# A change to a kernel

A Trainium2 kernel in Tile for eight cores. Each change is traced through the code before it is run; then its result is given, and at the end why.

## The inputs

From the reference program:

~~~python
kernel_name = 'mk_adj_preln_d4_adj_r2_ac5eaf'
~~~

The reference program's inputs, by name, type and shape, before any split over the cores:

~~~text
x: bfloat16 [128, 128, 128]
adj: bfloat16 [128, 128]
L0_gnn_Wg0: bfloat16 [128, 128]
L0_gnn_bg0: bfloat16 [128]
L0_gnn_Wg1: bfloat16 [128, 128]
L0_gnn_bg1: bfloat16 [128]
L0_gnn_Wih: bfloat16 [4, 512, 128]
L0_gnn_Whh: bfloat16 [4, 512, 128]
L0_gnn_bih: bfloat16 [4, 512]
L0_gnn_bhh: bfloat16 [4, 512]
L1_gnn_W1: bfloat16 [128, 128]
L1_gnn_b1: bfloat16 [128]
L1_gnn_W2: bfloat16 [128, 128]
L1_gnn_b2: bfloat16 [128]
L2_gnn_W1: bfloat16 [256, 128]
L2_gnn_b1: bfloat16 [256]
L2_gnn_g1: bfloat16 [256]
L2_gnn_be1: bfloat16 [256]
L2_gnn_W2: bfloat16 [128, 256]
L2_gnn_b2: bfloat16 [128]
L2_gnn_g2: bfloat16 [128]
L2_gnn_be2: bfloat16 [128]
L3_gnn_W1: bfloat16 [128, 256]
L3_gnn_W2: bfloat16 [256, 512]
L3_gnn_W3: bfloat16 [512, 128]
~~~

## The kernel

This version passes the check below. Parts that the changes do not touch are left out, as marked.

~~~python
import numpy as np
from concourse import mybir
F32=mybir.dt.float32; BF16=mybir.dt.bfloat16; I32=mybir.dt.int32
A=mybir.AluOpType; AF=mybir.ActivationFunctionType; AX=mybir.AxisListType
N=128
SC=4.0
F=64
J=16
LAG=2
SHAPES={"cols":([N,64],F32),"lam":([N,F],F32),"SG":([N,64],F32),"e":([N,N+1],F32),"IE":([N,2,N],F32),"BM":([N,2,N],F32),
    "PH":([N,16,2,18],F32),"ST":([N,2,8,2],F32),"Ncf":([N,F],F32),"Nc":([N,F+1],BF16),"iotab":([N,N],BF16),
    "Xn":([N,64],F32),"RS":([N,64],F32),"half":([N,8],F32),
    "lf_W0":([1,2,16],F32),"lf_W1":([1,2,16],F32),"lf_TH":([1,2,16],F32),"lf_FL":([1,1],F32)}
class Eig:
    def __init__(s, tc, pool, psum, adj):
        nc=s.nc=tc.nc; s.tc=tc; s.pool=pool; s.psum=psum
        s.held={}
        def T(n,sh=[N,N],d=F32):
            if n in s.held: return s.held[n]
            t=s.pool.tile(sh,d,name=n)
            return t
        s.T=T
        s.I=T("I"); s.shift=T("shift"); s.iota=T("iota"); s.pts=T("pts",[N,F])
        s.adjb=T("adjb",[N,N],BF16)
        nc.sync.dma_start(s.adjb[:],adj[:,:])
        pl=nc.gpsimd; v=nc.vector
        s.fz=T("fz",[N,512],BF16); v.memset(s.fz[:],0.0)
        rel=T("rel"); fl=dict(allow_small_or_imprecise_dtypes=True)
        pl.iota(rel[:],[[1,N]],base=0,channel_multiplier=-1,**fl)
        v.tensor_scalar(s.I[:],rel[:],0.0,None,A.is_equal)
        s.Ib=T("Ib",[N,N],BF16); v.tensor_scalar(s.Ib[:],rel[:],0.0,None,A.is_equal)
        pl.iota(s.pts[:],[[1,F]],base=0,channel_multiplier=F,**fl)
        pl.iota(s.iota[:],[[1,N]],base=0,channel_multiplier=0,**fl)
        s.pix=T("pix",[N,2]); pl.iota(s.pix[:],[[0,2]],base=0,channel_multiplier=1,**fl)
        v.tensor_scalar(s.shift[:],rel[:],1.0,None,A.is_equal)
    def filler(s,n):
        ft=s.P('fil')
        for a in n: s.mm(ft[:,0:a],s.Ib[:],s.fz[:,0:a])
    def hold(s,names):
        for n in names:
            sh,d=SHAPES.get(n,([N,N],F32)); s.held[n]=s.pool.tile(sh,d,name=n)
    def P(s,tag,n=N):
        return s.psum.tile([N,512],F32,name=tag,tag=tag)
    def mm(s,out,l,r,start=True,stop=True): s.nc.tensor.matmul(out,l,r,start=start,stop=stop)
    def bc(s,ap): return ap.broadcast_to([N,N])
    def setup(s):
        nc=s.nc; v=nc.vector; T=s.T
        s.a=T("a"); v.tensor_copy(s.a[:],s.adjb[:])
        s.filler([512]*9)
        pt=s.P("psA"); nc.tensor.transpose(pt[:,0:N],s.a[:],s.I[:])
        s.filler([512]*5)
        s.at=T("at"); v.tensor_copy(s.at[:],pt[:,0:N])
        c=s.c=T("cols",[N,64]); v.memset(c[:],0.0)
        v.reduce_sum(c[:,0:1],s.a[:],axis=AX.X); v.reduce_sum(c[:,1:2],s.at[:],axis=AX.X)
        jk=s.jk=T("jk")
        v.scalar_tensor_tensor(jk[:],s.a[:],1.0,s.I[:],A.mult,A.mult,accum_out=c[:,2:3])
        deg=c[:,3:4]
        v.tensor_tensor(deg,c[:,0:1],c[:,1:2],A.add); v.tensor_tensor(deg,deg,c[:,2:3],A.subtract)
        v.tensor_scalar(c[:,4:5],deg,1e-30,None,A.max)
        nc.scalar.activation(c[:,5:6],c[:,4:5],AF.Sqrt)
        v.reciprocal(c[:,6:7],c[:,5:6])
        v.tensor_tensor(c[:,9:10],c[:,6:7],c[:,6:7],A.mult); v.tensor_scalar(c[:,9:10],c[:,9:10],c[:,4:5],-0.5,A.mult,A.mult)
        v.scalar_tensor_tensor(c[:,6:7],c[:,9:10],1.5,c[:,6:7],A.add,A.mult)
        v.tensor_scalar(c[:,7:8],deg,0.0,None,A.is_gt)
        di=c[:,8:9]; v.tensor_tensor(di,c[:,6:7],c[:,7:8],A.mult)
        ps=s.P("psB"); s.mm(ps[:,0:N],s.bc(di),s.I[:])
        t=T("As");
        v.tensor_tensor(t[:],s.a[:],s.at[:],A.add)
        v.tensor_scalar(jk[:],s.I[:],deg,2.0,A.mult,A.mult)
        v.tensor_tensor(t[:],jk[:],t[:],A.subtract)
        v.tensor_scalar(t[:],t[:],di,0.5*SC,A.mult,A.mult)
        v.tensor_tensor(t[:],t[:],ps[:,0:N],A.mult)
        v.scalar_tensor_tensor(t[:],s.I[:],-SC,t[:],A.mult,A.add)
        s.As=t
        v.tensor_reduce(c[:,10:11],t[:],AX.X,A.add,apply_absolute_value=True)
        v.scalar_tensor_tensor(jk[:],t[:],1.0,s.I[:],A.mult,A.mult,accum_out=c[:,11:12])
        v.tensor_reduce(c[:,12:13],c[:,11:12],AX.X,A.add,apply_absolute_value=True)
        v.tensor_tensor(c[:,12:13],c[:,10:11],c[:,12:13],A.subtract)
        v.tensor_tensor(c[:,13:14],c[:,11:12],c[:,12:13],A.add)
        v.tensor_tensor(c[:,14:15],c[:,11:12],c[:,12:13],A.subtract)
        ps=s.P("psC"); s.mm(ps[:,0:N],s.bc(c[:,13:14]),s.I[:]); s.mm(ps[:,N:2*N],s.bc(c[:,14:15]),s.I[:])
        v.tensor_reduce(c[:,15:16],ps[:,0:N],AX.X,A.max)
        v.tensor_reduce(c[:,16:17],ps[:,N:2*N],AX.X,A.min)
        v.tensor_tensor(c[:,17:18],c[:,15:16],c[:,16:17],A.subtract)
        v.tensor_scalar(c[:,18:19],c[:,17:18],1.002/(N*F),None,A.mult)
        s.h=c[:,18:19]
        v.tensor_scalar(c[:,19:20],c[:,17:18],-0.001,None,A.mult)
        v.tensor_tensor(c[:,20:21],c[:,16:17],c[:,19:20],A.add); s.lo=c[:,20:21]
        s.lam=T("lam",[N,F]); v.tensor_scalar(s.lam[:],s.pts[:],s.h,s.lo,A.mult,A.add)
    def lanczos(s, steps=N, sturm=True, fill=None, burst=8, hook=None):
        nc=s.nc; v=nc.vector; T=s.T; tc=s.tc; ac=nc.scalar
        X=s.X=T("X"); R=s.R=T("R"); N2=s.N2=T("N2"); gam=s.gam=T("gam"); e2=s.e2=T("e2"); s.ne2=T("ne2")
        W2=128 if sturm else 1
        fill=((),(),(),(512,384),(256,)) if sturm else (((384,),(384,),(128,),(512,512,512)) if hook else ((256,),(256,),(256,),(512,384)))
        BT=T("BT"); sm=T("lsm",[N,16]); jk=T("ljk")
# ... lines 96 to 100 left out
        def filler(n):
            for a in n: s.mm(ft[:,0:a],Ib[:],fz[:,0:a])
# ... lines 103 to 110 left out
        def st_u(k):
            pk=p[k%3]
            if k%32==0 and k>0:
                pm=p[(k+2)%3]
                v.tensor_tensor(pm[:],pm[:],psc2[:],A.mult)
                v.tensor_tensor(pk[:],pk[:],psc2[:],A.mult)
            v.scalar_tensor_tensor(us[k%2][:],s.lam[:],gam[:,k:k+1],pk[:],A.subtract,A.mult)
            if k>0: ac.activation(v1[k%2][:],p[(k+2)%3][:],AF.Copy,scale=e2[:,k:k+1])
# ... lines 119 to 132 left out
        def st_c(k):
            ch=k//8; sg=sgn[ch%2]
            (v if ch==15 else nc.gpsimd).tensor_tensor(prod[:],sg[:,0:8*F],sg[:,F:9*F],A.mult)
        def st_m(k):
            ch=k//8
            for j in range(8): s.mm(cnt[:,0:F],Ib[:],prod[:,j*F:(j+1)*F],start=(ch==0 and j==0),stop=(ch==15 and j==7))
        STADD=v
        with tc.manual_schedule(engines={mybir.EngineType.PE,mybir.EngineType.DVE}):
          for k in range(steps):
            x=X[:,k:k+1]; r=R[:,k:k+1]; n2=N2[:,k:k+1]; resc=k%8==7; o=8*(k%2)
# ... lines 143 to 185 left out
    def neg(s,steps): s.nc.vector.tensor_scalar(s.ne2[:,0:steps],s.e2[:,0:steps],-1.0,None,A.mult)
    def counts(s):
        s.nc.vector.tensor_copy(s.T("Ncf",[N,F])[:],s.cntps[:,0:F])
    def bprep(s):
        nc=s.nc; v=nc.vector; T=s.T
        s.Nc=T("Nc",[N,F+1],BF16); v.tensor_copy(s.Nc[:,F:F+1],s.pix[:,0:1])
        s.iotab=T("iotab",[N,N],BF16); nc.gpsimd.tensor_copy(s.iotab[:],s.iota[:])
    def bins(s):
        nc=s.nc; v=nc.vector; T=s.T; c=s.c
# ... lines 195 to 199 left out
        H=T("bH",[N,N],BF16)
# ... lines 201 to 207 left out
    def vprep(s):
# ... lines 209 to 216 left out
        S=s.S=8; L=s.L=16
# ... lines 218 to 220 left out
    def vecs(s):
        nc=s.nc; v=nc.vector; T=s.T; c=s.c; S=s.S; L=s.L; PH=s.PH; ST=s.ST; e=s.e
        D=T("D"); v.tensor_scalar(D[:],s.gam[:],s.l0,-1.0,A.subtract,A.mult)
        C=T("C",[N,2,N])
# ... lines 225 to 232 left out
        M=T("vM",[N,2*S,2,2]); mx=T("vmx",[N,2*S]);
        v.tensor_reduce(mx[:],PH[:,:,:,L:L+2],AX.XY,A.max,apply_absolute_value=True)
        v.reciprocal(mx[:],mx[:])
        v.tensor_tensor(M[:],PH[:,:,:,L+1:L-1:-1],mx[:].unsqueeze(2).unsqueeze(3).broadcast_to([N,2*S,2,2]),A.mult)
# ... lines 237 to 247 left out
        R=T("vR",[N,2,N]); Rv=R[:].rearrange("p d (s l) -> p (d s) l",l=L)
# ... lines 249 to 273 left out
        QT=s.QT=T("QT"); v.tensor_copy(QT[:],xt[:,0:N])
# ... lines 275 to 278 left out
        ZT=T("ZT"); v.tensor_copy(ZT[:],pz[:,0:N])
# ... lines 280 to 282 left out
    def gaps(s,lam,it):
        nc=s.nc; v=nc.vector
        LR=s.LR=s.T("LR%d"%it); W=s.W=s.T("Wg%d"%it)
        pc=s.P("fil"); s.mm(pc[:,0:N],s.bc(lam),s.I[:])
        nc.scalar.copy(LR[:],pc[:,0:N])
        v.scalar_tensor_tensor(W[:],LR[:],lam,s.I[:],A.subtract,A.add)
        v.reciprocal(W[:],W[:])
        nc.gpsimd.tensor_tensor(W[:],W[:],s.I[:],A.subtract)
    def refine(s,it):
# ... lines 292 to 310 left out
        if it==0: s.gaps(c[:,38:39],1)
    def raw(s,pack):
        nc=s.nc; v=nc.vector; c=s.c; T=s.T
        qt=s.QT
        sel=T("sel",[N,4])
        for i,cc in enumerate((64,32,16)): nc.gpsimd.tensor_tensor(sel[:,i:i+1],s.I[:,cc-1:cc],s.I[:,cc:cc+1],A.add)
        nc.gpsimd.tensor_copy(sel[:,3:4],s.I[:,0:1])
        ps=s.P("psD"); s.mm(ps[:,0:4],qt[:],sel[:])
# ... lines 319 to 325 left out
        m=T("smk",[N,4])
        for i,cc in ((0,64),(1,32),(2,16)):
            v.tensor_scalar(w[:,4+i:5+i],sq[:,i:i+1],s.ne2[:,cc:cc+1],-1.0/1.136e-13,A.mult,A.mult)
        v.tensor_scalar(m[:,0:3],w[:,4:7],w[:,2:3],None,A.is_gt); v.memset(m[:,3:4],1.0)
        v.tensor_scalar(w[:,8:11],m[:,0:3],-1.0,1.0,A.mult,A.add)
# ... lines 331 to 338 left out
        v.tensor_scalar(sq[:,3:4],sq[:,3:4],-1.0,None,A.add)
        v.tensor_tensor(pack[:,N:N+4],sq[:],m[:],A.mult)
        v.tensor_copy(pack[:,0:N],s.UT[:])
class Tracker:
    def __init__(s,e):
        s.e=e; nc=s.nc=e.nc; v=nc.vector; T=e.T
        s.G=T("G"); s.Xn=T("Xn",[N,64]); s.RS=T("RS",[N,64]); s.trk=T("trk",[N,16*8]); s.half=T("half",[N,1])
        v.tensor_copy(s.G[:],e.I[:]); v.memset(e.SG[:],0.0); v.memset(s.half[:],0.5); v.memset(e.SG[:,0:1],1.0); v.memset(s.trk[:,0:1],-2e-6)
    def pe(s,k):
        k-=1
        if k<1: return
        s.pg=s.e.P("x5"); s.e.mm(s.pg[:,0:N-k],s.e.bc(s.Xn[:,k:k+1]),s.G[:,k:])
    def a(s,k):
# ... lines 352 to 357 left out
        G=s.G; q=s.Xn[:,k:k+1]; m=N-k; pg=s.pg; al=pg[:,0:1]
        t=s.trk[:,16*(k%8):16*(k%8)+16]; tl=s.trk[:,16*((k-1)%8):16*((k-1)%8)+1]
        v.tensor_scalar(t[:,1:2],al,tl,2.0,A.is_ge,A.mult)
        v.tensor_scalar(t[:,2:3],t[:,1:2],-1.0,None,A.add)
        v.tensor_scalar(e.SG[:,k:k+1],t[:,1:2],-1.0,1.0,A.mult,A.add)
        v.tensor_scalar(t[:,0:1],t[:,1:2],2e-6,-2e-6,A.mult,A.add)
        v.tensor_scalar(t[:,3:4],al,t[:,2:3],1.0,A.mult,A.add)
        v.scalar_tensor_tensor(t[:,5:6],G[:,k:k+1],t[:,2:3],q,A.mult,A.add)
    def b(s,k):
        e=s.e; v=s.nc.vector; k-=1
        if k<1: return
        G=s.G; m=N-k; t=s.trk[:,16*(k%8):16*(k%8)+16]; pg=s.pg
        v.reciprocal(t[:,4:5],t[:,3:4])
        v.tensor_scalar(t[:,6:7],t[:,5:6],t[:,4:5],-1.0,A.mult,A.mult)
        v.scalar_tensor_tensor(G[:,k+1:],pg[:,1:m],t[:,6:7],G[:,k+1:],A.mult,A.add)
class Leaf:
    n=16; ITERS=30
    fresh=True
    def __init__(s,e): s.e=e; s.nc=e.nc; s.T=e.T
    def again(s): s.fresh=True
    def prep(s):
        e=s.e; nc=s.nc; v=nc.vector; T=s.T; n=s.n
        d=s.d=T("lf_d",[N,n]); b=s.b=T("lf_b",[N,n]); c=s.c=T("lf_c",[N,16])
        s.ne=e.ne2
        nc.scalar.activation(b[:],e.ne2[:,1:n+1],AF.Sqrt,scale=-1.0)
        v.tensor_scalar(d[:],e.gam[:,0:n],SC,None,A.add)
        v.tensor_tensor(d[:,n-1:n],d[:,n-1:n],b[:,n-1:n],A.subtract)
        lam=T("lf_lam",[N,F]); v.tensor_scalar(lam[:],e.lam[:],SC,None,A.add)
        p=[T("lf_p%d"%i,[N,F]) for i in range(3)]; u=T("lf_u",[N,F])
        sg=T("lf_sg",[N,(n+1)*F],BF16)
        v.memset(p[2][:],0.0); v.memset(p[0][:],1.0); v.memset(sg[:,0:F],1.0)
        for k in range(n):
            pk=p[k%3]; pm=p[(k+2)%3]; pn=p[(k+1)%3]
            v.scalar_tensor_tensor(u[:],lam[:],d[:,k:k+1],pk[:],A.subtract,A.mult)
            v.scalar_tensor_tensor(pn[:],pm[:],s.ne[:,k:k+1],u[:],A.mult,A.add)
            nc.scalar.activation(sg[:,(k+1)*F:(k+2)*F],pn[:],AF.Sign)
        pr=T("lf_pr",[N,n*F],BF16)
        v.tensor_tensor(pr[:],sg[:,0:n*F],sg[:,F:(n+1)*F],A.mult)
        ct=T("lf_ct",[N,F]); v.tensor_reduce(ct[:],pr[:].rearrange("p (a f) -> p f a",f=F),AX.X,A.add)
        le=T("lf_le",[N,n]); tmp=T("lf_tmp",[N,F])
        for j in range(n):
            v.tensor_scalar(tmp[:],ct[:],float(2*j-n),0.0,A.is_le,A.add,accum_out=le[:,j:j+1])
        on=T("lf_on",[N,1]); v.memset(on[:],1.0)
        ps=e.P("psA"); s.e.mm(ps[0:n,0:1],le[:],on[:])
        th=s.th=T("lf_th",[n,1])
        v.tensor_scalar(th[:],ps[0:n,0:1],-0.5,e.h[0:n,:],A.add,A.mult)
        v.tensor_scalar(th[:],th[:],e.lo[0:n,:],SC,A.add,A.add)
        s.th0=T("lf_th0",[n,1]); v.tensor_copy(s.th0[:],th[:]); s.le=le
        for it in range(2): s.twist(it)
        z=s.z; I=e.I[0:n,0:n]
        s.W=[T("lf_W%d"%i,[1,2,n]) for i in range(2)]; s.TH=T("lf_TH",[1,2,n])
        ps=e.P("psB")
        e.mm(ps[0:1,0:n],z[:,n-1:n],I); e.mm(ps[0:1,n:2*n],z[:,0:1],I); e.mm(ps[0:1,2*n:3*n],th[:],I); e.mm(ps[0:1,3*n:4*n],th[:],I)
        v.tensor_copy(s.W[0][:].rearrange("p a b -> p (a b)"),ps[0:1,0:2*n]); v.tensor_copy(s.TH[:].rearrange("p a b -> p (a b)"),ps[0:1,2*n:4*n])
        s.FL=T("lf_FL",[1,1]); v.memset(s.FL[:],1.0)
    def twist(s,it):
        e=s.e; nc=s.nc; v=nc.vector; n=s.n
        if it==0:
            for nm in ("D","qf","qb","rf","rb","g","g2","zf","zb","z","aU","bD"): setattr(s,nm,s.T("lf_"+nm+"_",[n,n]))
            v.memset(s.aU[:,n-1:n],0.0); v.memset(s.bD[:,0:1],0.0)
        D,qf,qb,rf,rb,g,g2,zf,zb,z,aU,bD=(getattr(s,k)[:] for k in ("D","qf","qb","rf","rb","g","g2","zf","zb","z","aU","bD"))
# ... lines 419 to 427 left out
        v.tensor_scalar(g2,g,-1.0,None,A.mult); v.tensor_tensor(g2,g,g2,A.max)
        v.scalar_tensor_tensor(g2,e.iota[0:n,0:n],1e-9,g2,A.mult,A.add)
        v.tensor_reduce(c[:,0:1],g2,AX.X,A.min)
        v.tensor_scalar(g2,g2,c[:,0:1],None,A.is_equal)
        v.scalar_tensor_tensor(g,g,1.0,g2,A.mult,A.mult,accum_out=c[:,1:2])
# ... lines 433 to 437 left out
        v.scalar_tensor_tensor(g,z,1.0,z,A.mult,A.mult,accum_out=c[:,2:3])
# ... lines 439 to 443 left out
    def iterate(s,it,pool=False):
        nc=s.nc; v=nc.vector; n=s.n
        if s.fresh:
            s.fresh=False
            s.SQ=s.T("lf_SQ",[1,4,n]); s.S=s.T("lf_S",[1,64]); s.V=s.T("lf_V",[1,10,n])
        SQ=s.SQ; S=s.S; V=s.V; W=s.W[it%2]; Wo=s.W[(it+1)%2]; TH=s.TH; th=TH[:,0,:]
        o=32*(it%2); sc=lambda i,j=1: S[:,o+i:o+i+j]
        w=W[:,0,:]; vv=V[:,0,:]; a=sc(6); d1=sc(7)
        v.tensor_tensor(SQ[:,0:2,:],W[:],W[:],A.mult)
        v.tensor_reduce(sc(25),w,AX.X,A.max,apply_absolute_value=True)
        v.tensor_tensor(SQ[:,2:4,:],SQ[:,0:2,:],TH[:],A.mult)
        v.tensor_reduce(sc(20),SQ[:,0,:],AX.X,A.max)
        v.tensor_reduce(sc(0,4),SQ[:],AX.X,A.add)
        v.reciprocal(sc(4,2),sc(0,2))
        v.reciprocal(sc(26),sc(25))
        v.tensor_tensor(sc(6,2),sc(2,2),sc(4,2),A.mult)
        v.scalar_tensor_tensor(vv,th,a,w,A.subtract,A.mult)
        v.tensor_scalar(V[:,6,:],SQ[:,0,:],sc(20),None,A.is_lt)
        v.tensor_tensor(sc(24),d1,a,A.subtract)
        v.scalar_tensor_tensor(V[:,1,:],vv,1.0,vv,A.mult,A.mult,accum_out=sc(8))
        v.tensor_scalar(sc(8),sc(8),1e-36,None,A.max)
        v.scalar_tensor_tensor(V[:,2,:],V[:,1,:],1.0,th,A.mult,A.mult,accum_out=sc(9))
        v.reciprocal(sc(10),sc(8))
        v.scalar_tensor_tensor(V[:,8,:],V[:,1,:],sc(4),V[:,6,:],A.mult,A.mult,accum_out=sc(14))
        v.tensor_tensor(sc(11),sc(8),sc(4),A.mult)
        v.tensor_tensor(sc(12),sc(9),sc(10),A.mult)
        v.tensor_scalar(sc(16),sc(11),4.0,None,A.mult)
        v.tensor_tensor(sc(15),sc(12),a,A.subtract)
        v.scalar_tensor_tensor(sc(13),sc(12),float(np.float32(5.9604645e-8)**2),a,A.mult,A.mult)
        v.tensor_tensor(sc(18),sc(15),sc(15),A.mult)
        v.tensor_tensor(sc(14),sc(14),sc(13),A.is_le)
        if pool:
            nc.gpsimd.memset(sc(17),0.5)
            nc.gpsimd.tensor_tensor(sc(18),sc(18),sc(16),A.add); nc.gpsimd.tensor_tensor(sc(17),sc(18),sc(17),A.pow)
        else: nc.scalar.activation(sc(17),sc(18),AF.Sqrt,bias=sc(16))
        v.tensor_scalar(sc(19),sc(15),0.0,0.5,A.is_ge,A.subtract)
        v.scalar_tensor_tensor(sc(21),sc(15),-1.0,sc(15),A.mult,A.max)
        v.tensor_scalar(sc(22),sc(14),-1e8,1e8,A.mult,A.add)
        v.scalar_tensor_tensor(sc(19),sc(16),sc(22),sc(19),A.mult,A.mult)
        v.tensor_tensor(sc(21),sc(17),sc(21),A.add)
        v.tensor_scalar(V[:,2,:],th,a,sc(22),A.subtract,A.mult)
        v.tensor_scalar(V[:,8,:],vv,sc(14),1e8,A.mult,A.mult)
        v.reciprocal(sc(23),sc(21))
        v.scalar_tensor_tensor(V[:,8,:],w,sc(22),V[:,8,:],A.mult,A.add)
        v.tensor_scalar(V[:,6,:],V[:,6,:],sc(22),1.0,A.max,A.min)
        v.scalar_tensor_tensor(V[:,3,:],sc(19).broadcast_to([1,n]),sc(23),V[:,2,:],A.mult,A.add)
        v.tensor_scalar(sc(28),sc(14),1e-8,None,A.add)
        v.scalar_tensor_tensor(V[:,3,:],V[:,3,:],0.0,V[:,3,:],A.is_equal,A.add)
        v.scalar_tensor_tensor(V[:,8,:],V[:,8,:],sc(26),V[:,6,:],A.mult,A.mult)
        v.reciprocal(V[:,7,:],V[:,3,:])
        v.scalar_tensor_tensor(V[:,9,:],W[:,1,:],sc(28),V[:,6,:],A.mult,A.mult)
        v.tensor_tensor(Wo[:,0,:],V[:,7,:],V[:,8,:],A.mult)
        v.tensor_tensor(Wo[:,1,:],V[:,9,:],V[:,3,:],A.mult)
        v.tensor_tensor(sc(23),sc(19),sc(23),A.mult)
        v.scalar_tensor_tensor(sc(24),sc(24),sc(22),sc(23),A.mult,A.add)
        v.tensor_scalar(sc(24),sc(24),0.0,-2.0,A.is_gt,A.mult)
        v.scalar_tensor_tensor(s.FL[:],sc(24),1.0,s.FL[:],A.add,A.mult)
    def finish(s,pack):
        e=s.e; nc=s.nc
        on=s.T("lf_o1",[1,N]); nc.vector.memset(on[:],1.0)
        ps=e.P("psC"); e.mm(ps[:,0:1],on[:],s.FL[:])
        nc.vector.tensor_copy(pack[:,N+7:N+8],ps[:,0:1])
import concourse.bass as bass
from concourse.replica_groups import get_cc_xor_peer_info
from concourse.kernels.custom_comms.mesh import tile_mesh_alltoall_device
RG=[list(range(8))]
B=16
s_end=object(); ST1=1; ST3=2
class Net:
    def __init__(s, tc, pool, psum, ins, e):
        s.nc=tc.nc; s.tc=tc; s.pool=pool; s.psum=psum; s.ins=ins; s.e=e; s.i=0; s.evi=0
        s.tags=["n0","n1"]; s.evm=None; s.keep={}; s.pat="va"
    def T(s,n,sh,d=BF16):
        if n in s.keep: return s.keep[n]
        return s.pool.tile(sh,d,name=n)
    def hold(s,n,sh,d=BF16): s.keep[n]=s.pool.tile(sh,d,name=n)
    def np(s,d=F32):
        t=s.tags[s.i%len(s.tags)]; s.i+=1
        return s.psum.tile([N,512] if d==F32 else [N,1024],d,name=t,tag=t)
    def mm(s,out,l,r,start=True,stop=True): s.nc.tensor.matmul(out,l,r,start=start,stop=stop)
    def ev(s,out,in_,relu=False,bias=None,eng=None):
        nc=s.nc
        eng=eng or s.evm
        if eng is None:
            eng=s.pat[s.evi%len(s.pat)]; s.evi+=1
        if eng=="a":
            nc.scalar.activation(out,in_,AF.Relu if relu else AF.Identity,bias=bias if bias is not None else 0.0)
        elif relu:
            if bias is None: nc.vector.tensor_scalar(out,in_,0.0,None,A.max)
            else: nc.vector.tensor_scalar(out,in_,bias,0.0,A.add,A.max)
        elif bias is not None: nc.vector.tensor_scalar(out,in_,bias,None,A.add)
        else: nc.vector.tensor_copy(out,in_)
    def w(s,n,sh,src):
        t=s.T("w_"+n,sh); s.nc.sync.dma_start(t[:],src); return t
    def load0(s):
        nc=s.nc; ins=s.ins; T=s.T
        dq=nc.sync.dma_start
        s.xb=T("xb",[N,NL,N]); x=ins["x"].rearrange("b t d -> t b d")
        dq(s.xb[:,0:B,:],x[:,bass.ds(s.pid*B,B),:])
        for j in range(3): dq(s.xb[:,B+4*j:B+4*j+4,:],x[:,bass.ds((s.pid&3)*4+(80+16*j),4),:])
        w=s.w
        s.wih=w("wih",[N,16,N],ins["L0_gnn_Wih"].rearrange("p (g u) h -> u (p g) h",u=N))
# ... lines 546 to 553 left out
    def load1(s):
        ins=s.ins; T=s.T; w=s.w; dq=s.nc.sync.dma_start
        s.L1W1=w("l1w1",[N,N],ins["L1_gnn_W1"][:,:]); s.L1W2=w("l1w2",[N,N],ins["L1_gnn_W2"][:,:])
        s.vec=T("vec",[8,N])
        for j,nm in enumerate(("L1_gnn_b1","L2_gnn_g2","L2_gnn_be2")):
            dq(s.vec[j:j+1,:],ins[nm][None,:])
        dq(s.vec[3:5,:],ins["L2_gnn_g1"].rearrange("(a u) -> a u",u=N))
        dq(s.vec[5:7,:],ins["L2_gnn_be1"].rearrange("(a u) -> a u",u=N))
# ... lines 562 to 587 left out
    def prep1(s):
        nc=s.nc; v=nc.vector; T=s.T; e=s.e; Ib=e.Ib
        nc.gpsimd.memset(s.keep["ones1"][:],1.0); s.ones1=s.keep["ones1"]
        vf=T("vf",[8,N],F32); v.tensor_copy(vf[0:7,:],s.vec[0:7,:])
        ps=s.np(); nc.tensor.transpose(ps[:,0:7],vf[0:7,:],e.I[0:7,0:7])
        s.vc=T("vc",[N,8],F32); s.ev(s.vc[:,0:7],ps[:,0:7])
        s.w1T=T("w1T",[N,2,N]); s.w2T=T("w2T",[N,2,N])
        pt=s.np(BF16)
        for a in range(2):
            nc.tensor.transpose(pt[:,a*N:(a+1)*N],s.L2W1[:,a,:],Ib[:])
            nc.tensor.transpose(pt[:,(2+a)*N:(3+a)*N],s.L2W2[:,a*N:(a+1)*N],Ib[:])
        s.ev(s.w1T[:].rearrange("a b c -> a (b c)"),pt[:,0:256]); s.ev(s.w2T[:].rearrange("a b c -> a (b c)"),pt[:,256:512])
        c=e.c
        d=T("dg2",[N,4],F32)
        v.tensor_scalar(d[:,0:1],c[:,3:4],1.0,None,A.add)
        nc.scalar.activation(d[:,1:2],d[:,0:1],AF.Sqrt); v.reciprocal(d[:,2:3],d[:,1:2])
        ps=s.np(); s.mm(ps[:,0:N],d[:,2:3].broadcast_to([N,N]),e.I[:])
        ah=T("ahf",[N,N],F32); nc.gpsimd.tensor_tensor(ah[:],e.at[:],e.I[:],A.add)
        nc.gpsimd.tensor_scalar(ah[:],ah[:],d[:,2:3],0.0,A.mult,A.add)
        s.ahT=T("ahT",[N,N]); v.tensor_tensor(s.ahT[:],ah[:],ps[:,0:N],A.mult)
        s.wtT=T("wtT",[N,N]); nc.gpsimd.tensor_tensor(s.wtT[:],e.at[:],e.at[:],A.mult)
    def l0(s):
# ... lines 610 to 612 left out
        for g in range(NL//4):
            g1=T("g1_%d"%(g%2),[N,512]); s.agg(g1[:],h0,g,s.adjT[:])
            ps=s.np(); s.mm(ps[:],s.Wg0[:],g1[:],True,False)
            s.mm(ps[:],s.bg0[:],s.rs2[:].rearrange(f),False,True)
            h1=T("h1_%d"%(g%2),[N,512]); s.ev(h1[:],ps[:],relu=True)
            ps=s.np()
            s.mm(ps[:],s.on1[:],s.bg1[:].rearrange(f),True,False)
            for j in range(4): s.mm(ps[:,j*N:(j+1)*N],h1[:,j*N:(j+1)*N],s.Wg1[:],False,j==3)
            y2=T("y2_%d"%(g%2),[N,512]); s.ev(y2[:],ps[:])
            ps=s.np()
            for j in range(4): s.mm(ps[:,j*N:(j+1)*N],y2[:,j*N:(j+1)*N],s.adjT[:])
            s.ev(h2[:,4*g:4*g+4,:].rearrange(f),ps[:],relu=True)
        k=0
        for p in range(1,5):
            nw=N//p; sizes={1:[4]*7,2:[7]*4,3:[10,9,9],4:[14,14]}[p]
            G=[]; b0=0
            for nb in sizes: G.append(dict(b=b0,nb=nb,h=None,c=None)); b0+=nb
            for t in range(p):
                for S in G:
                    b0=S["b"]; nb=S["nb"]; n=nb*nw
                    x=h2[:,b0:b0+nb,t:t+p*(nw-1)+1:p]
                    gates={}
                    for gi,nm in ((0,"i"),(2,"g"),(1,"f"),(3,"o")):
                        if nm=="f" and t==0: continue
                        ps=s.np(); pv=ps[:,0:n].rearrange("p (a b) -> p a b",b=nw)
                        s.mm(pv,s.wihT[:,4*(p-1)+gi,:],x,True,t==0)
                        if t: s.mm(pv,s.whhT[:,4*(p-1)+gi,:],S["h"][:,0:n].rearrange("p (a b) -> p a b",b=nw),False,True)
                        o=T("lg_%s%d"%(nm,k%2),[N,512])
                        nc.scalar.activation(o[:,0:n],ps[:,0:n],AF.Tanh if nm=="g" else AF.Sigmoid,bias=s.bl[:,4*(p-1)+gi:4*(p-1)+gi+1])
                        gates[nm]=o
                    c=T("lc_%d"%(k%5),[N,512],F32)
                    v.tensor_tensor(c[:,0:n],gates["i"][:,0:n],gates["g"][:,0:n],A.mult)
# ... lines 645 to 662 left out
    def take4(s,main=False):
        nc=s.nc; v=nc.vector; T=s.T; pl=nc.gpsimd; ac=nc.scalar
        r3=s.rcv[:,0:4,:].rearrange("p a (b c) -> p (a b) c",c=N)
        sm=T("l1sm",[N,B],F32); sq=T("l1sq",[N,B],F32); jk=T("l1jk",[N,N])
        for b in range(B):
            ac.activation(s.x1[:,b,:],r3[:,b,:],AF.Copy,accum_out=sm[:,b:b+1])
            ac.activation(jk[:],r3[:,b,:],AF.Square,accum_out=sq[:,b:b+1])
        mv=T("l1mv",[N,3,B],F32)
        pl.tensor_scalar(mv[:,0,:],sm[:],1.0/N,0.0,A.mult,A.add)
        pl.tensor_tensor(mv[:,1,:],mv[:,0,:],mv[:,0,:],A.mult)
        pl.tensor_scalar(mv[:,2,:],sq[:],1.0/N,0.0,A.mult,A.add)
        pl.tensor_tensor(mv[:,1,:],mv[:,2,:],mv[:,1,:],A.subtract)
        pl.tensor_scalar(mv[:,1,:],mv[:,1,:],0.0,1e-5,A.max,A.add)
        r=T("l1r",[N,2,B],F32);
        if main: ac.activation(mv[:,2,:],mv[:,1,:],AF.Sqrt); v.reciprocal(r[:,0,:],mv[:,2,:])
        else: pl.memset(r[:,1,:],-0.5); pl.tensor_tensor(r[:,0,:],mv[:,1,:],r[:,1,:],A.pow)
        pl.tensor_tensor(r[:,1,:],mv[:,0,:],r[:,0,:],A.mult); pl.tensor_scalar(r[:,1,:],r[:,1,:],-1.0,0.0,A.mult,A.add)
        for b in range(B):
            ac.activation(s.h[:,b,:],r3[:,b,:],AF.Relu,bias=r[:,1,b:b+1],scale=r[:,0,b:b+1])
    def ln(s,src,nm,B=B,h=None):
        nc=s.nc; v=nc.vector; T=s.T
        st=T("st_"+nm,[N,B,6],F32); mv=T("mv_"+nm,[N,B,2],F32)
        for b in range(B):
            v.bn_stats(st[:,b,:],src[:,b,:]); v.bn_aggr(mv[:,b,:],st[:,b,:])
        r=T("r_"+nm,[N,B],F32); nb=T("nb_"+nm,[N,B],F32)
        eps=T("eps_"+nm,[N,1],F32); nc.gpsimd.memset(eps[:],1e-5)
        nc.scalar.activation(r[:],mv[:,:,1],AF.Sqrt,bias=eps[:])
        v.reciprocal(r[:],r[:])
        v.scalar_tensor_tensor(nb[:],mv[:,:,0],-1.0,r[:],A.mult,A.mult)
        h=h or s.h
        for b in range(B):
            if b%2==0 or s.evm: nc.scalar.activation(h[:,b,:],src[:,b,:],AF.Relu,bias=nb[:,b:b+1],scale=r[:,b:b+1])
            else:
                v.tensor_scalar(h[:,b,:],src[:,b,:],r[:,b:b+1],nb[:,b:b+1],A.mult,A.add)
                v.tensor_scalar(h[:,b,:],h[:,b,:],0.0,None,A.max)
        return h
    def warm(s,k,src):
        ft=s.psum.tile([N,512],F32,name="fil",tag="fil")
        for i in range(k): s.mm(ft[:],s.e.Ib[:],src)
    def lng(s,src,nm,g):
        nc=s.nc; v=nc.vector; T=s.T; q=slice(4*g,4*g+4)
        st=T("st_"+nm,[N,B,6],F32); mv=T("mv_"+nm,[N,B,2],F32)
        r=T("r_"+nm,[N,B],F32); nb=T("nb_"+nm,[N,B],F32)
        for b in range(4*g,4*g+4): v.bn_stats(st[:,b,:],src[:,b,:])
        for b in range(4*g,4*g+4): v.bn_aggr(mv[:,b,:],st[:,b,:])
        nc.scalar.activation(r[:,q],mv[:,q,1],AF.Sqrt,bias=s.eps[:])
        v.reciprocal(r[:,q],r[:,q])
        v.scalar_tensor_tensor(nb[:,q],mv[:,q,0],-1.0,r[:,q],A.mult,A.mult)
        for b in range(4*g,4*g+4):
            if b%2==0: nc.scalar.activation(s.h[:,b,:],src[:,b,:],AF.Relu,bias=nb[:,b:b+1],scale=r[:,b:b+1])
            else:
                v.tensor_scalar(s.h[:,b,:],src[:,b,:],r[:,b:b+1],nb[:,b:b+1],A.mult,A.add)
                v.tensor_scalar(s.h[:,b,:],s.h[:,b,:],0.0,None,A.max)
    def agg(s,out,h,g,rhs):
        ps=s.np()
        for j in range(4): s.mm(ps[:,j*N:(j+1)*N],h[:,4*g+j,:],rhs)
        s.ev(out,ps[:])
    def addT(s,dst,src,hT,B=B):
        nc=s.nc
        for g in range(B//4):
            pt=s.np(BF16)
            for j in range(4): nc.tensor.transpose(pt[:,j*N:(j+1)*N],hT[:,4*g+j,:],s.e.Ib[:])
            f="p a b -> p (a b)"
            nc.vector.tensor_tensor(dst[:,4*g:4*g+4,:].rearrange(f),pt[:,0:512],src[:,4*g:4*g+4,:].rearrange(f),A.add)
    def l1b(s,g):
        nc=s.nc; v=nc.vector; T=s.T; e=s.e; h=s.h
        Ub=s.Ub; UTb=s.UTb
        s.x2=s.x1; f="p a b -> p (a b)"
        ag=T("ag1_%d"%g,[N,512]); s.agg(ag[:],h,g,Ub[:])
        yield
        ps=s.np(); s.mm(ps[:],s.L1W1[:],ag[:])
        hm=T("hm1_%d"%g,[N,512]); s.ev(hm[:],ps[:],relu=True,bias=s.vc[:,0:1])
        yield
        s.warm(1,hm[:])
        ps=s.np(); s.mm(ps[:],s.ones1[:],s.b2r[:].rearrange(f),True,False)
        for j in range(4): s.mm(ps[:,j*N:(j+1)*N],hm[:,j*N:(j+1)*N],s.L1W2[:],False,j==3)
        o=T("o1_%d"%g,[N,512]); s.ev(o[:],ps[:])
        yield
        ps=s.np(); s.mm(ps[:],UTb[:],o[:])
        v.tensor_tensor(s.x2[:,4*g:4*g+4,:].rearrange(f),ps[:],s.x1[:,4*g:4*g+4,:].rearrange(f),A.add)
        yield
    @staticmethod
    def drive(gens,stagger):
        t=0; gens=list(gens); live=set(range(len(gens)))
        while live:
            for g in sorted(live):
                if t>=g*stagger and next(gens[g],s_end) is s_end: live.discard(g)
            t+=1
    def bnx(s,st,k,nm):
        nc=s.nc; v=nc.vector; T=s.T; tc=s.tc
        mine=T("bm_"+nm,[N,k,2],F32); every=T("be_"+nm,[N,8,k,2],F32)
        for a in range(k): v.bn_aggr(mine[:,a,:],st[:,a,:,:])
        with tc.collective(replica_groups=RG,shared_outs=[every[:]],sems=1) as cc:
            (rv,)=cc.sems
            cc.remote_dma_broadcast_einops(every[:],mine[:],remote_sem=rv,repeat="R p k f -> S p R k f")
            cc.wait_inc(rv,16,acquire=[every[:]])
        m=T("gm_"+nm,[N,k],F32); va=T("gv_"+nm,[N,k],F32); d=T("gd_"+nm,[N,8,k],F32)
        v.tensor_reduce(m[:],every[:,:,:,0].rearrange("p r k -> p k r"),AX.X,A.add)
        v.tensor_scalar(m[:],m[:],0.125,None,A.mult)
        for a in range(k): v.tensor_scalar(d[:,:,a],every[:,:,a,0],m[:,a:a+1],None,A.subtract)
        v.tensor_tensor(d[:],d[:],d[:],A.mult)
        v.tensor_tensor(d[:],d[:],every[:,:,:,1],A.add)
        v.tensor_reduce(va[:],d[:].rearrange("p r k -> p k r"),AX.X,A.add)
        eps=T("eps_"+nm,[N,1],F32); nc.gpsimd.memset(eps[:],1e-5)
        nc.scalar.activation(va[:],va[:],AF.Sqrt,bias=eps[:],scale=0.125)
        v.reciprocal(va[:],va[:])
        return m,va
    def l2(s):
        nc=s.nc; v=nc.vector; T=s.T; e=s.e; h=s.h
        s.eps=T("eps",[N,1],F32); nc.gpsimd.memset(s.eps[:],1e-5)
        xw=T("xw",[N,2,2048]); st=T("bst",[N,2,4,6],F32)
        def part(g):
            yield from s.l1b(g)
            s.lng(s.x2,"l2",g)
            yield
            ag=T("ag2_%d"%g,[N,512]); s.agg(ag[:],h,g,s.ahT[:])
            yield
            s.warm(1,ag[:])
            for a in range(2):
                ps=s.np(); s.mm(ps[:],s.w1T[:,a,:],ag[:])
                v.bn_stats(st[:,a,g,:],ps[:])
                nc.scalar.copy(xw[:,a,g*512:(g+1)*512],ps[:])
            yield
        s.pat="a"
        s.drive([part(g) for g in range(4)],ST1)
        s.warm(10,xw[:,1,1536:2048])
        m,r=s.bnx(st,2,"bn1")
        sc=T("bsc",[N,2],F32); sh=T("bsh",[N,2],F32)
        v.tensor_tensor(sc[:],s.vc[:,3:5],r[:],A.mult); v.tensor_tensor(sh[:],m[:],sc[:],A.mult); v.tensor_tensor(sh[:],s.vc[:,5:7],sh[:],A.subtract)
        hh=xw; o=T("o2",[N,B,N]); st2=T("bst2",[N,1,4,6],F32); f="p a b -> p (a b)"
        for g in range(4):
            sl=slice(g*512,(g+1)*512)
            nc.scalar.activation(hh[:,0,sl],xw[:,0,sl],AF.Relu,bias=sh[:,0:1],scale=sc[:,0:1])
            v.tensor_scalar(hh[:,1,sl],xw[:,1,sl],sc[:,1:2],sh[:,1:2],A.mult,A.add)
            v.tensor_scalar(hh[:,1,sl],hh[:,1,sl],0.0,None,A.max)
            ps=s.np(); s.mm(ps[:],s.w2T[:,0,:],hh[:,0,sl],True,False); s.mm(ps[:],s.w2T[:,1,:],hh[:,1,sl],False,True)
            s.warm(1,hh[:,1,sl])
            v.bn_stats(st2[:,0,g,:],ps[:]); nc.scalar.copy(o[:,4*g:4*g+4,:].rearrange(f),ps[:])
        s.warm(14,o[:,12:16,:].rearrange(f))
        m,r=s.bnx(st2,1,"bn2")
        sc=T("bsc2",[N,1],F32); sh=T("bsh2",[N,1],F32)
        v.tensor_tensor(sc[:],s.vc[:,1:2],r[:],A.mult)
        dg=T("dg",[N,N]); nc.scalar.activation(dg[:],e.I[:],AF.Copy,scale=sc[:])
        v.tensor_tensor(sh[:],m[:],sc[:],A.mult); v.tensor_tensor(sh[:],s.vc[:,2:3],sh[:],A.subtract)
        pr=s.np(); s.mm(pr[0:1,0:N],sh[:],e.I[:])
        row=T("shrow",[1,N]); nc.scalar.copy(row[:],pr[0:1,0:N])
        s.x3=s.x2
        def add(g):
            ps=s.np()
            for j in range(4):
                s.mm(ps[:,j*N:(j+1)*N],o[:,4*g+j,:],dg[:],j==0,False)
            s.mm(ps[:],s.ones1[:],row[:].unsqueeze(1).broadcast_to([1,4,N]),False,True)
            v.tensor_tensor(s.x3[:,4*g:4*g+4,:].rearrange(f),ps[:],s.x2[:,4*g:4*g+4,:].rearrange(f),A.add)
        s.add=add
    def l3(s,out):
        nc=s.nc; v=nc.vector; T=s.T; e=s.e; tc=s.tc; f="p a b -> p (a b)"; h=s.h
        every=[nc.dram_tensor("every%d"%g,[8,4,N,N],BF16) for g in range(4)]; mine=[T("mine%d"%g,[N,4,N]) for g in range(4)]
        with tc.collective(replica_groups=RG,shared_outs=[t[:] for t in every],sems=4) as cc:
            EP=mybir.EngineType
            def move(g):
                for arm in tc.SwitchCoreId([EP.Pool,EP.SP]):
                    r=arm.logical%8
                    if r:
                        if g<4:
                            to=get_cc_xor_peer_info(arm.logical,r,node_id_4=arm.node_id_4)
                            cc.remote_dma(every[g][r].rearrange("b n o -> n b o"),mine[g][:],remote_sem=cc.sems[g],
                                pid=to.peer_pid,routing_id=to.peer_routing_id,dma_engine_mask=to.peer_dma_mask)
                    else:
                        if g==0: cc.wait_entry_barrier(synchronizes=[])
                        if g<4: nc.sync.dma_start(out[4*g:4*g+4,:,:].rearrange("b n o -> n b o"),mine[g][:])
                        if g:
                            cnt=sum(bin(get_cc_xor_peer_info(arm.logical+q,q,node_id_4=arm.node_id_4).peer_dma_mask).count("1") for q in range(1,8))
                            cc.wait_inc(cc.sems[g-1],cnt,acquire=[every[g-1][:]])
                            nc.sync.dma_start(out.rearrange("(r b) n o -> r b n o",b=B)[1:8,4*g-4:4*g].rearrange("r b (p n) o -> r (b p) (n o)",n=4),
                                every[g-1][1:8].rearrange("r b (p n) o -> r (b p) (n o)",n=4))
            s.pat="aava"
            def part(g):
                s.add(g)
                yield
                s.lng(s.x3,"l3",g)
                yield
                ag=T("ag3_%d"%g,[N,512]); s.agg(ag[:],h,g,s.wtT[:])
                yield
                h1=T("h31_%d"%g,[N,4,2*N])
                for a in range(2):
                    ps=s.np()
                    for j in range(2): s.mm(ps[:,j*256:(j+1)*256],ag[:,(2*a+j)*N:(2*a+j+1)*N],s.L3W1[:])
                    s.ev(h1[:,2*a:2*a+2,:].rearrange(f),ps[:],relu=True)
                yield
                g2=T("g32_%d"%g,[N,2,512])
                for a in range(2):
                    ps=s.np()
                    for j in range(4): s.mm(ps[:,j*N:(j+1)*N],h1[:,j,a*N:(a+1)*N],s.wtT[:])
                    s.ev(g2[:,a,:],ps[:])
                yield
                h2=T("h32_%d"%g,[N,4,512])
                for q in range(4):
                    ps=s.np()
                    for a in range(2): s.mm(ps[:],s.L3W2[:,a,q*N:(q+1)*N],g2[:,a,:],a==0,a==1)
                    s.ev(h2[:,q,:],ps[:],relu=True)
                    if q==1: yield
                yield
                s3=T("s3_%d"%g,[N,4,N])
                ps=s.np()
                for j in range(4):
                    for q in range(4): s.mm(ps[:,j*N:(j+1)*N],h2[:,q,j*N:(j+1)*N],s.L3W3[:,q,:],q==0,q==3)
                s.ev(s3[:].rearrange(f),ps[:])
                yield
                ps=s.np(); s.mm(ps[:],s.wtT[:],s3[:].rearrange(f))
                v.tensor_tensor(mine[g][:].rearrange(f),ps[:],s.x3[:,4*g:4*g+4,:].rearrange(f),A.add)
                move(g)
                yield
            s.drive([part(g) for g in range(4)],ST3)
            move(4)
    def exchange(s,pack):
        nc=s.nc; v=nc.vector; tc=s.tc; T=s.T
        every=T("pk_all",[N,8,N+8])
        with tc.collective(replica_groups=RG,shared_outs=[every[:]],sems=1) as cc:
            (rv,)=cc.sems
            cc.remote_dma_broadcast_einops(every[:],pack[:],remote_sem=rv,repeat="R p f -> S p R f")
            cc.wait_inc(rv,16,acquire=[every[:]])
        t=T("sg4",[N,4],F32); sg=T("sg1",[N,1],F32)
        v.tensor_tensor(t[:],every[:,LEAF,N+4:N+8],every[:,TRK,N+4:N+8],A.add)
        v.scalar_tensor_tensor(t[:],every[:,MAIN,N:N+4],1.0,t[:],A.mult,A.mult,accum_out=sg[:])
        s.UTb=T("UTb",[N,N]); v.tensor_scalar(s.UTb[:],every[:,MAIN,0:N],sg[:],None,A.mult)
        pt=s.np(BF16); nc.tensor.transpose(pt[:,0:N],s.UTb[:],s.e.Ib[:])
        s.Ub=T("Ub",[N,N]); v.tensor_copy(s.Ub[:],pt[:,0:N])
LEAF=5; TRK=6; MAIN=7; NL=28
def input_shard_spec():
    return {}
def kernel(tc, ins, outs):
    nc=tc.nc
    pid=nc.partition_id()
    with tc.sbuf_pool(name="sb",bufs=1) as pool, tc.psum_pool(name="ps",bufs=1) as psum:
        e=Eig(tc,pool,psum,ins["adj"])
        n=Net(tc,pool,psum,ins,e); n.pid=pid
        n.load1()
        pack=pool.tile([N,N+8],BF16,name="pack"); nc.gpsimd.memset(pack[:],0.0)
        n.snd=pool.tile([N,8,512],BF16,name="snd"); n.rcv=pool.tile([N,8,512],BF16,name="rcv"); nc.gpsimd.memset(n.snd[:],0.0)
        n.on1=pool.tile([1,N],BF16,name="on1"); nc.gpsimd.memset(n.on1[:],1.0)
        n.hold("x1",[N,B,N],F32); n.hold("h_ln",[N,B,N]); n.hold("ones1",[1,N]); n.hold("vc",[N,8],F32)
        n.hold("w1T",[N,2,N]); n.hold("w2T",[N,2,N]); n.hold("ahT",[N,N]); n.hold("wtT",[N,N])
        n.x1=n.keep["x1"]; n.h=n.keep["h_ln"]
        e.hold(["a","at","cols","As","lam","SG","X","R","N2","gam","e2","ne2","e","IE","BM","PH","ST","Ncf","Nc","iotab",
            "lf_W0","lf_W1","lf_TH","lf_FL"])
        e.SG=e.T("SG"); lf=Leaf(e); post=["n0","n1","psA","psB","psC","psD","fil","x5"]
        CUT=27
        def arm(p): e.pool=n.pool=p
        with tc.sbuf_pool(name="sb2",bufs=1) as pool2:
            arm(pool2)
            with tc.If(pid!=MAIN) as c1:
                e.setup()
                with tc.If(pid<LEAF) as c2:
                    n.tags=post; n.evm=None
                    n.load0(); n.prep0(); n.l0(); n.ln(n.x1,"l1"); n.prep1()
                with c2.Else():
                    with tc.If(pid==LEAF) as c3:
                        e.lanczos(steps=17,sturm=False)
                        lf.prep()
                        for i in range(CUT): lf.iterate(i)
                    with c3.Else():
                        e.lanczos(steps=64,sturm=False,hook=Tracker(e))
            with c1.Else():
                e.setup(); e.lanczos(); e.counts(); e.bprep()
        tile_mesh_alltoall_device(tc,n.rcv[:],n.snd[:],replica_groups=RG)
        with tc.sbuf_pool(name="sb4",bufs=1) as pool4:
            arm(pool4)
            with tc.If(pid==MAIN) as c4:
                n.tags=["n0","n1"]; n.evm="a"
                e.bins(); e.vecs(); e.refine(0); e.refine(1); e.raw(pack)
                n.take4(True); n.prep1()
            with c4.Else():
                with tc.If(pid>=LEAF) as c5:
                    n.take4(); n.prep1()
                    with tc.If(pid==LEAF) as c6:
                        lf.again()
                        for i in range(CUT,lf.ITERS): lf.iterate(i,pool=True)
                        lf.finish(pack)
                    with c6.Else():
                        for i,cc in enumerate((64,32,16)): nc.vector.tensor_copy(pack[:,N+4+i:N+5+i],e.SG[:,cc-1:cc])
        with tc.sbuf_pool(name="sb3",bufs=1) as pool3:
            arm(pool3)
            n.evm=None; n.tags=post[:6]+post[7:]
            n.exchange(pack); n.l2(); n.l3(outs[0])
~~~

## The check

Each version is built for the chip and then run in the instruction-level simulator with its race detector on. The run must end, and the outputs must be finite and agree with the reference within bounds. A version can fail by a data race, a semaphore race, a deadlock, NaN or inf, wrong values, a read of memory that it has not written, or a refusal by the build. The simulator fills memory that was never written with NaN and refuses most reads of bytes that still belong to an earlier tile. Tile gives a tile its slot at its first write; tiles of one tag take their slots in the order in which the code first writes them, while other ready work may be reordered; a deadlock over slots is found when the kernel is built.

## Change 1, to the kernel above

~~~diff
--- before.py
+++ after.py
@@ -882,7 +882,7 @@
             cc.remote_dma_broadcast_einops(every[:],pack[:],remote_sem=rv,repeat="R p f -> S p R f")
             cc.wait_inc(rv,16,acquire=[every[:]])
         t=T("sg4",[N,4],F32); sg=T("sg1",[N,1],F32)
-        v.tensor_tensor(t[:],every[:,LEAF,N+4:N+8],every[:,TRK,N+4:N+8],A.add)
+        v.tensor_copy(t[:,0:3],every[:,TRK,N+4:N+7]); v.tensor_copy(t[:,3:4],every[:,LEAF,N+7:N+8])
         v.scalar_tensor_tensor(t[:],every[:,MAIN,N:N+4],1.0,t[:],A.mult,A.mult,accum_out=sg[:])
         s.UTb=T("UTb",[N,N]); v.tensor_scalar(s.UTb[:],every[:,MAIN,0:N],sg[:],None,A.mult)
         pt=s.np(BF16); nc.tensor.transpose(pt[:,0:N],s.UTb[:],s.e.Ib[:])
@@ -918,10 +918,14 @@
                 with c2.Else():
                     with tc.If(pid==LEAF) as c3:
                         e.lanczos(steps=17,sturm=False)
-                        lf.prep()
+                        lf.prep(); nc.gpsimd.memset(e.SG[:],0.0)
                         for i in range(CUT): lf.iterate(i)
                     with c3.Else():
                         e.lanczos(steps=64,sturm=False,hook=Tracker(e))
+                        nc.gpsimd.memset(e.T("lf_FL")[:],1.0)
+                        for i in range(2):
+                            nc.gpsimd.tensor_copy(e.T("lf_TH")[:,i,:],e.iota[0:1,1:17])
+                            for nm in ("lf_W0","lf_W1"): nc.gpsimd.tensor_copy(e.T(nm)[:,i,:],e.iota[0:1,1+8*i:17+8*i])
             with c1.Else():
                 e.setup(); e.lanczos(); e.counts(); e.bprep()
         tile_mesh_alltoall_device(tc,n.rcv[:],n.snd[:],replica_groups=RG)
@@ -934,12 +938,10 @@
             with c4.Else():
                 with tc.If(pid>=LEAF) as c5:
                     n.take4(); n.prep1()
-                    with tc.If(pid==LEAF) as c6:
-                        lf.again()
-                        for i in range(CUT,lf.ITERS): lf.iterate(i,pool=True)
-                        lf.finish(pack)
-                    with c6.Else():
-                        for i,cc in enumerate((64,32,16)): nc.vector.tensor_copy(pack[:,N+4+i:N+5+i],e.SG[:,cc-1:cc])
+                    lf.again()
+                    for i in range(CUT,lf.ITERS): lf.iterate(i,pool=True)
+                    lf.finish(pack)
+                    for i,cc in enumerate((64,32,16)): nc.vector.tensor_copy(pack[:,N+4+i:N+5+i],e.SG[:,cc-1:cc])
         with tc.sbuf_pool(name="sb3",bufs=1) as pool3:
             arm(pool3)
             n.evm=None; n.tags=post[:6]+post[7:]
~~~

### Trace

1. The diff, in order.
 - `exchange`: the add of the LEAF and TRK slices is replaced by two copies into `t` ("sg4", [N,4] F32), columns 0:3 from TRK N+4:N+7 and column 3 from LEAF N+7.
 - LEAF branch: `nc.gpsimd.memset(e.SG[:],0.0)` after `lf.prep()`.
 - Tracker branch: gpsimd fills `lf_FL` with 1.0, and both rows of `lf_TH`, `lf_W0` and `lf_W1` from `e.iota`.
 - After the all-to-all: the inner If on `pid==LEAF` goes. Cores 5 and 6 both run `again`, iterations 27 to 29, `finish` (PSUM tag psC, `pack` column N+7) and the three SG copies (`pack` N+4 to N+6).

2. Does `t` get complete, legal data? `every` is [N,8,N+8] BF16, so TRK N+4:N+7 is three columns and LEAF N+7:N+8 is one, matching `t[:,0:3]` and `t[:,3:4]`. VectorE SBUF copies converting bf16 to fp32 are ordinary. All four columns are written before the following `scalar_tensor_tensor(t[:],every[:,MAIN,N:N+4],1.0,t[:],...)`. The reads come after `cc.wait_inc(rv,16,acquire=[every[:]])`, and that line is untouched.

3. Are the values the same as the old sum? Formerly core 5 left N+4..N+6 at the memset zero and core 6 left N+7 at zero, so the sum was (TRK's three signs, LEAF's flag). The new copies pick exactly those. Whatever core 6 puts in N+7 and core 5 in N+4..N+6 is no longer read into `t`. Before `finish`, `pack` is zeroed whole by the gpsimd memset in `kernel`, and MAIN's part comes from `raw`, which is unchanged.

4. Names of the new fills. `e.hold([... "lf_W0","lf_W1","lf_TH","lf_FL"])` allocates from pool "sb" with SHAPES [1,2,16] and [1,1]. `T` returns `s.held[n]` when present, so `s.W`, `s.TH` and `s.FL` assigned in `lf.prep` are those same tiles, and `e.T("lf_TH")` in the tracker branch names the same bytes. `lf.prep` is traced before the later `iterate`, so the Python attributes exist. They live past the closing of "sb2".

5. Shapes of the fills. `e.T("lf_TH")[:,i,:]` is [1,16]; `e.iota[0:1,1:17]` is [1,16] fp32. For W, i=0 reads columns 1:17 and i=1 reads 9:25, both inside 128. `e.iota` was made in the outer pool by `pl.iota(s.iota[:],[[1,N]],...)`, so every byte is written. GpSimd reads and writes SBUF only here; the rule that it cannot touch PSUM is not met.

6. Does core 6 read anything unwritten in `iterate`? `again` sets `fresh`, so "lf_SQ", "lf_S" and "lf_V" come new from pool4. At it=27, `W=s.W[1]`, `Wo=s.W[0]`, o=32. SQ 0:2 then 2:4 are written before the reduce over SQ; V0, V6, V1, V2, V8 are each written before being read; scalars 0 to 26 and 28 appear as outputs before inputs. `Wo` rows 0 and 1 are both written at the end, so it=28 reads a full W[0], and it=29 reads a full W[1].

7. Does the made-up data produce NaN or inf on core 6? it=27: w=1..16, row 1 = 9..24, theta=1..16. sc0=1496, sc1=4696, sc2=18496, sc3=51136, so a≈12.36, d1≈10.89. sc8≈1.52e4, sc9≈1.45e5, sc12≈9.58, sc15≈-2.78, sc16≈40.6. sc18≈7.7, plus sc16 gives 48.3; `A.pow` with 0.5 gives 6.95. sc14: 7.9 <= 4e-13 is 0, so sc22=1e8. sc19≈-2.03e9, sc21≈9.73, and V3≈(theta-14.45)·1e8. The nearest integer leaves -0.45e8, so `reciprocal(V[:,7,:],...)` is finite. FL=(0+1)·1=1.

8. The later trips. New w≈(k/16)/(k-14.45), largest magnitude near 2 at k=14; row 1≈(k+8)(k-14.45), with magnitudes up to about 120. In it=28 a≈14.38, with sc0≈7.6, so reciprocals are of nonzero numbers. A shift landing exactly on an eigenvalue is met by `V[:,3,:],0.0,V[:,3,:],A.is_equal,A.add`, which makes a zero one. sc8 is floored at 1e-36. The pow base is a square plus four times a nonnegative quantity. Should the test sc14 go to 1, sc22 becomes 0 and V6 stays 0 or 1, giving finite products. it=29 has nothing that exceeds fp32: the 1e8 factors are divided out by V7 and by sc28=1e-8.

9. SG reads. Core 5 now copies `e.SG` columns 63, 31 and 15. Its setup never writes SG except by the new memset, which covers [N,64]. Core 6 has `memset(e.SG[:],0.0)` in Tracker and the per-column writes, so these three columns are written on either core.

10. Waits lost with the inner If. That block was a unit; now its instructions may interleave with `take4` and `prep1`. Is there an unordered pair? `iterate` touches lf_* tiles only, `finish` touches psC and `pack` N+7, while `prep1` uses tags n0 and n1 (set when the MAIN branch was traced). The copies write other `pack` columns. The GpSimd pow on sc17/sc18 and VectorE around it depend through `lf_S`; Tile draws those semaphores from tile accesses. `finish` reads FL from TensorE after the VectorE write, likewise tracked.

11. Slots. psC's earlier tiles are in `setup` and other code whose readers end in earlier blocks, and `finish` needs one psC tile evacuated by `tensor_copy(pack[:,N+7:N+8],ps[:,0:1])`. No ring of waits with n0/n1 is formed. The new tracker-branch lines allocate no tile beyond the held ones, and pool4 sees the same names as before, so space does not grow.

12. The fills against `lanczos(hook=...)`: its body is partly left out, but the printed manual schedule names PE and DVE only, and the new gpsimd lines stand after the call, touching only held lf_* tiles and reading `iota`.

13. Weighing: no fault was found. The riskiest new access is core 6's `iterate` on filler state, closed by the fills of `lf_W1`, `lf_TH` and `lf_FL` and by the finite numbers of step 7; the output is isolated by the LEAF-only copy of column N+7. A pass is expected, with some doubt left for how the builder treats tiles first written in sibling branches.

Verdict before the run: it passes the check (chance of passing: 87 in 100).

### Result

The version passed the check.

## Why change 1 passed

A near version produced NaN or inf:

~~~text
concourse.bass_interp.WorkerFailure: Worker process crashed during simulation: 7 (exit code 1)
Worker 7 raised bass_rust.NonfiniteError: lf_S_9911 has 2 nonfinite elements, 100%
~~~

From that version to this one:

~~~diff
--- before.py
+++ after.py
@@ -923,5 +923,8 @@
                     with c3.Else():
                         e.lanczos(steps=64,sturm=False,hook=Tracker(e))
-                        for nm in ("lf_W0","lf_W1","lf_TH","lf_FL"): nc.gpsimd.memset(e.T(nm)[:],1.0)
+                        nc.gpsimd.memset(e.T("lf_FL")[:],1.0)
+                        for i in range(2):
+                            nc.gpsimd.tensor_copy(e.T("lf_TH")[:,i,:],e.iota[0:1,1:17])
+                            for nm in ("lf_W0","lf_W1"): nc.gpsimd.tensor_copy(e.T(nm)[:,i,:],e.iota[0:1,1+8*i:17+8*i])
             with c1.Else():
                 e.setup(); e.lanczos(); e.counts(); e.bprep()
~~~

The riskiest place is core 6, which now runs `lf.iterate` on filler state. If a trip writes `Wo` as all zeros, the next trip's `v.reciprocal(sc(4,2),sc(0,2))` divides by two zeros.

The near version filled W, TH and FL with 1.0. Worked by hand, its trip 27 gives a=1 and `vv`=0. `V[:,6,:]`, the test `SQ[:,0,:]` below its own maximum, is 0 everywhere because all squares are equal. Then sc(14) and sc(13) are 0, the `A.is_le` test sets sc(14) to 1, and sc(22) becomes 0. V6 therefore stays 0, and both rows of `Wo` are multiplied to 0. In trip 28 sc(0) and sc(1) are 0, so the reciprocal writes exactly two infinities. That fits "2 nonfinite elements, 100%" in `lf_S`. The instruction is likely, since the message names only the tile. Among the printed branches only pids 5 and 6 iterate, so how "Worker 7" is numbered is not shown.

The ramps from `e.iota[0:1,1:17]` and `e.iota[0:1,1+8*i:17+8*i]` prevent this. With distinct values sc(14) starts near 7.9, the test gives 0, sc(22) is 1e8, and V6 is clamped to 1. The new W is nonzero, and sc(0) in trip 28 is about 7.6. The rule comes from the code's arithmetic. `exchange` copies only LEAF's column N+7 into `t`, so core 6's flag cannot reach the output.

The trace in hindsight. The forecast was right. Step 7 decided it, with step 8: recounted, 1496, 4696, 18496, 51136, a≈12.36, the 6.95 root and the (theta-14.45)·1e8 shift all hold, as does sc0≈7.6 in trip 28. Step 8 left a gap: its sc14=1 case stops at "finite products" and does not follow an all-zero V6 into the next trip's reciprocal, which is the near version's failure. Its claim for trip 29 gave no numbers; the pass settles it for this run. Step 12 rested partly on the left-out `lanczos` lines. The doubt in step 13 about tiles first written in sibling branches is settled for the build and simulator only; no chip run is shown.

To carry over. When a core is made to run another core's iteration on filler data, work the filler through at least two trips: equal values can make a masked update write all zeros, and the next trip's reciprocal then gives inf even though the result is discarded.
